# A change to a kernel

A Trainium2 kernel in raw Bass. Each change is traced through the code before it is run; then its result is given, and at the end why.

## The inputs

From the reference program:

~~~python
kernel_name = 'mk_audio_tower_d2_tok_audfeat256_r4_ff097e'
~~~

The reference program's inputs, by name, type and shape:

~~~text
x: float32 [16, 4, 256]
L0_tok_W1: float32 [64, 4]
L0_tok_b1: float32 [64]
L0_tok_W2: float32 [64, 64]
L0_tok_b2: float32 [64]
L0_tok_W3: float32 [64, 4]
L0_tok_b3: float32 [64]
L0_tok_W4: float32 [64, 64]
L0_tok_b4: float32 [64]
L0_attn_Wq: float32 [64, 64]
L0_attn_Wk: float32 [64, 64]
L0_attn_Wv: float32 [64, 64]
L0_attn_w_mlp: float32 [32]
L0_attn_b_mlp: float32 [1]
L0_ffn_router_w: float32 [8, 64]
L0_ffn_w1: float32 [8, 64, 64]
L0_ffn_b1: float32 [8, 64]
L0_ffn_w2: float32 [8, 64, 64]
L0_ffn_b2: float32 [8, 64]
L1_attn_time_w: float32 [512]
L1_attn_time_mix_k: float32 [1, 1, 64]
L1_attn_time_mix_v: float32 [1, 1, 64]
L1_attn_time_mix_r: float32 [1, 1, 64]
L1_attn_Wk: float32 [64, 64]
L1_attn_Wv: float32 [64, 64]
L1_attn_Wr: float32 [64, 64]
L1_attn_Wo: float32 [64, 64]
L1_ffn_W_gat: float32 [64, 16]
L1_ffn_att_src: float32 [4, 4]
L1_ffn_att_dst: float32 [4, 4]
L1_ffn_b_gat: float32 [16]
L1_ffn_ln_gamma: float32 [16]
L1_ffn_ln_beta: float32 [16]
L1_ffn_W1: float32 [4, 64, 128]
L1_ffn_b1: float32 [4, 128]
L1_ffn_W2: float32 [4, 128, 64]
L1_ffn_b2: float32 [4, 64]
L1_ffn_edge_index: int32 [2, 262144]
~~~

## The kernel

This version passes the check below. Parts that the changes do not touch are left out, as marked.

~~~python
import concourse.bass as bass
from concourse import mybir
from contextlib import ExitStack
P = 128
def audio_tower(nc, t):
    f32 = mybir.dt.float32
    ALU = mybir.AluOpType
    ACT = mybir.ActivationFunctionType
    AX = mybir.AxisListType
    ds = bass.ds
    NB, L, D = 8, 256, 64
    COLS = NB * L
    CH = 512
    NCH = COLS // CH
    TILES = COLS // P
    STEPS = 8
    G = 2
    NG = 2 * G
    QT = 32
    TPP = L // QT
    NR = 16
    E = 8
    EPS = 1e-5
    BIG = 1e30
    E1, HEADS = 4, 4
    f16, i32 = mybir.dt.float16, mybir.dt.int32
    NE = 262144
    EPP = NE // P
    GEN = EPP
    M = 4096
    NQ = M // P
    COUNT_IN = 16
    HT = 32
    XC = 104
    XT = 2 * XC
    RC = 16
    WL = 192
    GR, GS = 4, 56
    QG = NQ // GR
    ARENA = 34200
    K_MAX, K_SUM = 26, 20
    ctx = ExitStack()
    with ctx:
        def sb(name, shape, dt=f32):
            return ctx.enter_context(nc.sbuf_tensor(name, shape, dt))
        def sem(name):
            return ctx.enter_context(nc.semaphore(name))
        ps = ctx.enter_context(nc.psum_tensor("ps", [P, 8, CH], f32))
        arena = sb("arena", [P, ARENA])
        off = [0]
        def carve(shape, dt=f32):
            n = 1
            for d in shape:
                n *= d
            words = n * (2 if dt == f16 else 4) // 4
            a = arena[:, off[0]:off[0] + words]
            off[0] += words
            assert off[0] <= ARENA, off[0]
            a = a if dt == f32 else a.bitcast(dt)
            names = "abcd"[:len(shape)]
            if len(shape) > 1:
                a = a.rearrange("p (%s) -> p %s" % (" ".join(names), " ".join(names)), **dict(zip(names, shape)))
            return a
        h, dev, sq, nrm = [carve([COLS]) for _ in range(4)]
        x_sb = carve([COLS])[0:8]
        wt_sb = sb("wt_sb", [8, 2 * P])
        w_sb = sb("w_sb", [P, t["wmat"].shape[1]])
        c_sb = sb("c_sb", [P, t["cols"].shape[1]])
        slide = sb("slide", [P, 60])
        eye = sb("eye", [P, P])
        dyn = sb("dyn", [P, 8])
        rstd_t = sb("rstd_t", [P, 2 * TILES])
        a_sb = carve([COLS])
        up = carve([2, NB, L + 2])
        dn = carve([2, NB, L + 2])
        AFTER_TOK = [off[0]]
        q_sb = a_sb
        k_sb = dn[:, :, :, :].rearrange("p a b l -> p (a b l)")[:, 0:COLS]
        nq_sb, nk_sb = dev, sq
        v_sb = carve([TILES, P])
        relu = carve([NR, L])
        sc = sb("sc", [P, 2, L])
        st = sb("st", [P, 2, 4])
        vp = sb("vp", [P, 2, P])
        pT = sb("pT", [P, 2, 2, P])
        ao = sb("ao", [P, P])
        router = sb("router", [P, 16])
        moe_w = sb("moe_w", [P, 2, E, P])
        moe_b2 = sb("moe_b2", [16, P])
        pick = sb("pick", [16, E, P])
        rank_w = sb("rank_w", [P, E])
        lg, eq, s1, l2, s2 = [carve([2 * TILES, E]) for _ in range(5)]
        m1, mr = sb("m1", [P, 2 * TILES]), sb("mr", [P, 2 * TILES])
        cmbF = carve([COLS])[0:16]
        gbuf = carve([2, CH])
        gs = carve([2, CH])
        rk_raw = sb("rk_raw", [P, 3, P])
# ... lines 98 to 105 left out
        rw = carve([2, 2, L])
        off[0] = 4 * COLS
        hg, num, gtmp = [carve([NQ, 16]) for _ in range(3)]
        a_self, a_dst, a_top, a_y, den, e_self, e_alias, aliased = [carve([NQ, HEADS]) for _ in range(8)]
# ... lines 110 to 113 left out
        GATH_AT = [off[0]]
# ... lines 115 to 117 left out
        pn = carve([GR, QG, GS])
        T1_AT = [off[0]]
        t1 = carve([HEADS, QG, GS])
        t2 = carve([4, QG, GS])
# ... lines 122 to 127 left out
        outY = carve([TILES, 2, D])
        c_mask = arena[:, GATH_AT[0]:GATH_AT[0] + NQ * P].rearrange("p (q e) -> p q e", q=NQ)
        assert GATH_AT[0] + NQ * P <= T1_AT[0]
        c_pick = arena[:, COLS:COLS + NQ * P].rearrange("p (q e) -> p q e", q=NQ)
        c_diag = outY.rearrange("p t h f -> p (t h f)")[:, 0:6 * P].rearrange("p (r e) -> p r e", r=6)
        c_rhs = outY.rearrange("p t h f -> p (t h f)")[:, 6 * P:6 * P + NQ * 20].rearrange("p (q v) -> p q v", q=NQ)
        c_hot = outY.rearrange("p t h f -> p (t h f)")[:, 6 * P + NQ * 20:7 * P + NQ * 20]
        d_lo, d_hi = sb("d_lo", [P, EPP], f16), sb("d_hi", [P, EPP], f16)
        iota_x = sb("iota_x", [P, 64, HT], f16)[:, :, :]
        off[0] = COLS
        hot_lo = [carve([64, HT], f16) for _ in range(2)]
        hot_hi = [carve([64, HT], f16) for _ in range(2)]
        assert off[0] <= 3 * COLS
        off[0] = COLS
        e_src, e_dst, e_lo = [carve([EPP], i32) for _ in range(3)]
        assert off[0] <= 4 * COLS
        e_key = a_sb
        off[0] = AFTER_TOK[0]
        e_q, e_tmp = carve([EPP], i32), carve([EPP])
        off[0] = AFTER_TOK[0]
        hot = carve([XT, P], f16)
        off[0] = COLS
        slot_hot = [carve([2, WL], f16) for _ in range(4)]
        x_key = carve([XT])
# ... lines 152 to 157 left out
        hot_off = carve([XT // RC, P], f16)
        assert off[0] <= 4 * COLS
        w_gat = sb("w_gat", [P, 32])
        grow = sb("grow", [P, 5, 16])
# ... lines 162 to 166 left out
        table = nc.dram_tensor("gat_table", (M, 16), f32, kind="Internal").ap()
        q1f = sb("q1f", [P, GR * GS])
        table2 = nc.dram_tensor("gat_dst_table", (M, 8), f32, kind="Internal").ap()
# ... lines 170 to 189 left out
        hsb = sb("hsb", [64, 2, 64])
        nd = sb("nd", [P, NQ])
        s_key = sb("s_key", [P, GR, GS])
        s_idx = sb("s_idx", [P, GR * GS], i32)
        bad = sb("bad", [P, 4])
        W = {n: w_sb[:, i * P:(i + 1) * P] for i, n in enumerate(
            ["tok2", "tok4", "q", "k", "v", "mean"])}
        C = {n: c_sb[:, i:i + 1] for i, n in enumerate(["b1", "b2", "b3", "b4", "b_mlp", "mixk", "mixv", "mixr"] + ["moe_b1_%d" % e for e in range(E)])}
        s_w = sem("weights_loaded")
        s_c = sem("edge_constants_loaded")
        s_x = sem("x_loaded")
        dve_done = sem("dve_done")
        recip_done = sem("recip_done")
        vp_ready = sem("vp_ready")
        bias_ready, tok_a, tok_mm, tok_sum, tok_relu, tok_out_mm, h_tok = [sem(n) for n in (
            "bias_ready", "tok_a", "tok_mm", "tok_sum", "tok_relu", "tok_out_mm", "h_tok")]
        ln_mean, ln_dev, ln_sq, ln_var, ln_std, ln_rstd, ln_spread, ln_out = [
            sem("ln_" + n) for n in ("mean", "dev", "sq", "var", "std", "rstd", "spread", "out")]
        qk_mm, qk_copied, v_mm, v_copied = sem("qk_mm"), sem("qk_copied"), sem("v_mm"), sem("v_copied")
        relu_dve, relu_act, relu_used = sem("relu_dve"), sem("relu_act"), sem("relu_used")
        score_mm, score_read, max_ready, exp_ready, prob_ready = [sem(n) for n in (
            "score_mm", "score_read", "max_ready", "exp_ready", "prob_ready")]
        prob_T, pT_copied, pv_mm, ao_copied, ao_T, h_attn = [sem(n) for n in (
            "prob_T", "pT_copied", "pv_mm", "ao_copied", "ao_T", "h_attn")]
        lg_mm, ex_in, ex_done, cmb_ready, cmb_T, cmb_copied = [sem(n) for n in (
            "lg_mm", "ex_in", "ex_done", "cmb_ready", "cmb_T", "cmb_copied")]
        moe_hid, moe_bc, moe_gelu, moe_scaled, moe_used, moe_acc, h_moe = [sem(n) for n in (
            "moe_hid", "moe_bc", "moe_gelu", "moe_scaled", "moe_used", "moe_acc", "h_moe")]
        rk_scaled, rk_mm, rk_clip, rk_exp, rk_kv, rk_sums, rk_r, rk_sig, rk_gated, rk_y, h_rwkv = [sem(n) for n in (
            "rk_scaled", "rk_mm", "rk_clip", "rk_exp", "rk_kv", "rk_sums", "rk_r", "rk_sig", "rk_gated", "rk_y", "h_rwkv")]
        s_w2 = sem("late_weights_loaded")
        s_w3 = sem("last_weights_loaded")
        flag_in, flag_all, flag_ready, dve_tail, dve_live, gs_in, gs_out = [sem(n) for n in (
            "flag_in", "flag_all", "flag_ready", "dve_tail", "dve_live", "gs_in", "gs_out")]
        c_loaded, c_keyed, c_gathered, c_diagonal, c_rows, c_chain, c_tabled, c_table_written = [sem(n) for n in (
            "c_loaded", "c_keyed", "c_gathered", "c_diagonal", "c_rows", "c_chain", "c_tabled", "c_table_written")]
        c_free, c_paced, c_finished = sem("c_free"), sem("c_paced"), sem("c_finished")
        c_exp_in, c_exp_out, c_operands, c_summed = [sem(n) for n in ("c_exp_in", "c_exp_out", "c_operands", "c_summed")]
        gathered = [sem("gathered%d" % g) for g in range(GR)]
        gat_mm, hg_ready, hc_loaded, table_written, ge_in, ge_out, f_hid, f_gelu, f_out, f_copied, ones_ready = [sem(n) for n in (
            "gat_mm", "hg_ready", "hc_loaded", "table_written", "ge_in", "ge_out", "f_hid", "f_gelu", "f_out", "f_copied", "ones_ready")]
        outT_mm, outT_copied, s_out = sem("outT_mm"), sem("outT_copied"), sem("s_out")
        block = ctx.enter_context(nc.Block())
        out_v = t["out"].rearrange("(h b) l f -> h (b l) f", h=2).rearrange("h (t p) f -> p t h f", p=P)
        def ch(x, c):
            return x[:, c * CH:(c + 1) * CH]
        def seqs(x, k, c, off):
            return x[:, k, 2 * c:2 * c + 2, off:off + L]
        def seq_ps(b):
            return ps[:, b, :].rearrange("p (b l) -> p b l", b=2)
        LN_IN = [(h_tok, lambda c: c + 1), (h_attn, lambda c: 4 * (c + 1)), (h_moe, lambda c: c + 1),
                 (h_rwkv, lambda c: 2 * (c + 1))]
        def normed(k, c):
            return seqs(up, 0, c, 1) if k == 2 else ch(nrm, c)
        def cols2(x, k):
            return x.rearrange("p (b l) -> p b l", b=2) if k == 2 else x
        ON_ACT = [int(e % 5 in (1, 3)) for e in range(QT)]
        N_ACT = sum(ON_ACT)
        N_DVE = QT - N_ACT
        BEFORE = [sum(ON_ACT[:e]) for e in range(QT)]
        def query(e):
            return 8 * (e % 4) + e // 4
        def relu_free(eng, T, e):
            if isinstance(T, int):
                if T * QT + e - NR + 1 > 0:
                    eng.wait_ge(relu_used, T * QT + e - NR + 1)
            else:
                eng.wait_ge(relu_used, T * QT + (e - NR + 1))
        def wait(eng, s, v):
            if not isinstance(v, int) or v > 0:
                eng.wait_ge(s, v)
        e_loaded, e_digits, e_hot, e_hot_used, e_count, e_hsb, e_nd, e_nd_mm = [sem(n) for n in (
            "e_loaded", "e_digits", "e_hot", "e_hot_used", "e_count", "e_hsb", "e_nd", "e_nd_mm")]
        x_hot, x_count, x_cnt, x_off, x_slot, x_slot_used, x_routed, e_iota, e_done = [sem(n) for n in (
            "x_hot", "x_count", "x_cnt", "x_off", "x_slot", "x_slot_used", "x_routed", "e_iota", "e_done")]
        def live_edges_by_column(dve):
            ts, tt, stt = nc.vector.tensor_scalar, nc.vector.tensor_tensor, nc.vector.scalar_tensor_tensor
            att_s = grow[:, 0, :]
            PER = [K_MAX, K_SUM]
            base = [0, GEN * K_MAX + 8]
            def chained(pas, t_):
                n = [0]
                def link(ins):
                    n[0] += 1
                    ins.then_inc(c_chain, 1)
                    dve.wait_ge(c_chain, t_ * PER[pas] + (base[pas] + n[0]))
                return link, n
# ... lines 277 to 289 left out
            def source_scores(link, out_):
                link(tt(c_t[:, :], c_g[:, :], att_s, ALU.mult))
                link(nc.vector.reduce_sum(out_, c_t[:, :].rearrange("p (h e) -> p h e", h=HEADS), AX.X))
            nc.vector.memset(c_f[:, 3:4], 0.0).then_inc(c_free, 1)
            with dve.Fori(0, GEN) as t_:
                link, n = chained(0, t_)
                decode(link, 0, t_)
                dve.wait_ge(c_gathered, (t_ + 1) * 16)
                source_scores(link, c_v[:, 0:4])
                link(nc.vector.tensor_copy(c_v[:, 4:6], c_f[:, 1:3]))
                tt(c_diag, eye[:, :].unsqueeze(1).to_broadcast([P, 6, P]), c_v[:, :].unsqueeze(2).to_broadcast([P, 6, P]),
                   ALU.mult).then_inc(c_diagonal, 1)
                dve.wait_ge(c_rows, t_ + 1)
# ... lines 303 to 308 left out
                for hd in range(HEADS):
                    row = ps[:, hd // 3, (hd % 3) * P:(hd % 3 + 1) * P]
                    link(tt(c_pick, c_mask, row.unsqueeze(1).to_broadcast([P, NQ, P]), ALU.add))
                    link(nc.vector.reduce_max(c_top[:, :], c_pick, AX.X))
                    link(tt(a_top[:, :, hd], a_top[:, :, hd], c_top[:, :], ALU.max))
                assert n[0] == K_MAX, n[0]
            n = [GEN * K_MAX]
            def link(ins):
                n[0] += 1
                ins.then_inc(c_chain, 1)
                dve.wait_ge(c_chain, n[0])
            link(tt(a_y, a_top, a_dst, ALU.add))
            link(stt(a_top.rearrange("p q h -> p (q h)"), a_y.rearrange("p q h -> p (q h)"), 0.2,
                     a_y.rearrange("p q h -> p (q h)"), ALU.mult, ALU.max))
            link(nc.vector.memset(num, 0.0))
            link(nc.vector.memset(den, 0.0))
# ... lines 325 to 328 left out
            nc.vector.memset(c_row[:, 1, :], 0.0).then_inc(c_tabled, 1)
            with dve.Fori(0, GEN) as t_:
                link, n = chained(1, t_)
                decode(link, 1, t_)
# ... lines 333 to 335 left out
                link(tt(e4, e4, c_d[:, 0:4], ALU.add))
                link(stt(e4, e4, 0.2, e4, ALU.mult, ALU.max))
                link(tt(e4, e4, c_d[:, 4:8], ALU.subtract))
                ts(e4, e4, 0.0, None, ALU.min).then_inc(c_exp_in, 1)
# ... lines 340 to 353 left out
        def attend_and_mix(dve, link):
            ts, tt, stt = nc.vector.tensor_scalar, nc.vector.tensor_tensor, nc.vector.scalar_tensor_tensor
            att_s, att_d, b_gat, gamma, beta = [grow[:, j, :] for j in range(5)]
            def nodes(x):
                return x.unsqueeze(1).to_broadcast([P, NQ, 16])
            def q4(x):
                return x.rearrange("p q (h e) -> p q h e", h=HEADS)
            def flat(x, s_="p q f -> p (q f)"):
                return x.rearrange(s_)
# ... lines 363 to 388 left out
            def link_live(ins):
                nl[0] += 1
                ins.then_inc(dve_live, 1)
                dve.wait_ge(dve_live, nl[0])
            with dve.If(over < 1):
                for g in range(GR):
                    G_ = gath[:, g * GS:(g + 1) * GS, :]
                    S_ = g_src[:, g * GS:(g + 1) * GS, :]
# ... lines 397 to 407 left out
                    def over_w(x):
                        return x[:, qs, :].rearrange("p q h -> p h q").unsqueeze(3).to_broadcast([P, HEADS, QG, GS])
# ... lines 410 to 422 left out
            def link_tail(ins):
                nt[0] += 1
                ins.then_inc(dve_tail, 1)
                dve.wait_ge(dve_tail, nt[0])
# ... lines 427 to 457 left out
            def over_e1(x):
                return x.unsqueeze(2).to_broadcast([P, NQ, E1])
# ... lines 460 to 462 left out
            def first1(x, largest, pick_out):
                link_tail(tt(te, x, over_e1(largest), ALU.is_equal))
                link_tail(tt(te, te, ranks1, ALU.mult))
                link_tail(nc.vector.reduce_max(tmr, te, AX.X))
                link_tail(tt(pick_out, te, over_e1(tmr), ALU.is_equal))
# ... lines 468 to 485 left out
        def edges_dve(dve, link):
# ... lines 487 to 542 left out
            for t_ in range(XT):
                if t_ >= 4:
                    dve.wait_ge(x_slot_used, t_ - 3)
                for j, x in enumerate((x_A, x_B)):
                    ins = ts(slot_hot[t_ % 4][:, j, :], idxW[:, :], x_rank[:, t_:t_ + 1], x[:, t_:t_ + 1], ALU.is_equal, ALU.mult)
                ins.then_inc(x_slot, 1)
# ... lines 549 to 551 left out
            for g in range(GR):
# ... lines 553 to 555 left out
                for j in range(GS // 8):
                    k8 = s_key[:, g, 8 * j:8 * j + 8]
                    link(nc.vector.max(k8, l_g))
                    link(nc.vector.match_replace(l_g, k8, l_g, 0.0))
                link(nc.vector.reduce_max(bad[:, 2 + (g > 0):3 + (g > 0)], l_g, AX.X))
                if g:
                    link(tt(bad[:, 2:3], bad[:, 2:3], bad[:, 3:4], ALU.max))
            link(ts(flag[:, 0:1], bad[:, 1:2], -float(WL), None, ALU.add))
            link(tt(flag[:, 0:1], flag[:, 0:1], bad[:, 0:1], ALU.max))
            tt(flag[:, 0:1], flag[:, 0:1], bad[:, 2:3], ALU.max).then_inc(flag_in, 1)
            dve.wait_ge(flag_all, 1)
            link(ts(flag[:, 1:2], flag[:, 1:2], 0.0, 1.0, ALU.max, ALU.min))
            nc.vector.tensor_copy(flag_i[:, :], flag[0:1, 1:2]).then_inc(flag_ready, 1)
            flat = s_key[:, :, :].rearrange("p g s -> p (g s)")
# ... lines 570 to 574 left out
        STEPS_C = (EPP // HT - COUNT_1) // COUNT_IN
        def alias_hots(dve, n):
            if n >= 2:
                dve.wait_ge(e_hot_used, n - 1)
            for dst, d in ((hot_lo[n % 2], d_lo), (hot_hi[n % 2], d_hi)):
                ins = nc.vector.tensor_tensor(dst, d[:, n * HT:(n + 1) * HT].unsqueeze(1).to_broadcast([P, 64, HT]),
                                              iota_x, ALU.is_equal)
            ins.then_inc(e_hot, 1)
        def count_aliases(pe, m):
            pe.wait_ge(e_hot, m + 1)
            for j in range(HT):
                ins = nc.tensor.matmul(ps[0:64, 6, 0:64], hot_lo[m % 2][:, :, j], hot_hi[m % 2][:, :, j],
                                       start=(m in (0, COUNT_1) and j == 0),
                                       stop=(m in (COUNT_1 - 1, EPP // HT - 1) and j == HT - 1))
            ins.then_inc(e_hot_used, 1)
        def edges_places(pe):
# ... lines 591 to 599 left out
            LOW, ONES = cst[:, 1, :], cst[:, 2, :]
            mm(ps[:, 6, 0:P], LOW, cnt_sb[:, 0, :], start=True, stop=True)
            mm(ps[:, 7, 0:P], ONES, cnt_sb[:, 0, :], start=True, stop=False)
            mm(ps[:, 7, 0:P], LOW, cnt_sb[:, 1, :], start=False, stop=True)
            mm(ps[:, 4, 0:P], ONES, cnt_sb[:, 0, :], start=True, stop=False)
            mm(ps[:, 4, 0:P], ONES, cnt_sb[:, 1, :], start=False, stop=True).then_inc(x_off, 1)
        def edges_routes(pe):
            mm = nc.tensor.matmul
            for t_ in range(XT):
                pe.wait_ge(x_slot, t_ + 1)
                ins = mm(ps[:, 5, 0:2 * WL], hot[:, t_, :], slot_hot[t_ % 4].rearrange("p a b -> p (a b)"),
                         start=(t_ == 0), stop=(t_ == XT - 1))
                ins.then_inc(x_slot_used, 1)
            pe.wait_ge(x_slot_used, XT)
            mm(ps[0:32, 4, 256:257], eye[:, 0:32], eye[:, 0:1], start=True, stop=True).then_inc(x_routed, 1)
        def load_column(act, pas, t_):
            act.wait_ge(c_free, t_ + (pas * GEN + 1))
            for dst, k in ((c_src, 0), (c_dst, 1)):
                act.dma_start(dst[:, :], edge_cols[k][:, ds(t_, 1)], allow_slow_non_contiguous=True).then_inc(c_loaded, 16)
        edge_cols = t["edges"].rearrange("a (p k) -> a p k", p=P)
        def gather_live(pool):
            for w_ in range(GR * GS):
                nc.gpsimd.indirect_dma_start(gath[:, w_, :], None, table,
                                                 bass.IndirectOffsetOnAxis(ap=s_idx[:, w_:w_ + 1], axis=0)).then_inc(gathered[w_ // GS], 16)
        @block.gpsimd
        def _(pool):
            nc.gpsimd.iota(idx128[:, :], [[1, P]], base=0, channel_multiplier=0, allow_small_or_imprecise_dtypes=True).then_inc(e_iota, 1)
            nc.gpsimd.iota(idxW[:, :], [[1, WL]], base=0, channel_multiplier=0, allow_small_or_imprecise_dtypes=True).then_inc(e_iota, 1)
            nc.gpsimd.iota(idxXT[:, :], [[1, XT]], base=0, channel_multiplier=0, allow_small_or_imprecise_dtypes=True).then_inc(e_iota, 1)
            nc.gpsimd.iota(iota_x, [[1, 64], [0, HT]], base=0, channel_multiplier=0, allow_small_or_imprecise_dtypes=True).then_inc(e_iota, 1)
            nc.gpsimd.memset(c_w[:, :], 0.0).then_inc(c_paced, 1)
            nc.gpsimd.iota(lane_id[:, :], [[1, 1]], base=0, channel_multiplier=1, allow_small_or_imprecise_dtypes=True).then_inc(e_iota, 1)
            nc.gpsimd.iota(idxQ[:, :], [[1, NQ]], base=0, channel_multiplier=0, allow_small_or_imprecise_dtypes=True).then_inc(e_iota, 1)
            pool.wait_ge(flag_in, 1)
            nc.gpsimd.partition_all_reduce(flag[:, 1:2], flag[:, 0:1], P, bass.bass_isa.ReduceOp.max).then_inc(flag_all, 1)
            pool.wait_ge(e_done, 1)
            pool.wait_ge(flag_ready, 1)
            pool.wait_ge(table_written, 16)
            over = pool.value_load(flag_i[0:1, 0:1], min_val=0, max_val=1)
            with pool.If(over < 1):
                gather_live(pool)
            with pool.Else():
                with pool.Fori(0, GEN) as t_:
                    pool.wait_ge(c_paced, t_ + 1)
                    pool.wait_ge(c_keyed, t_ + 1)
                    nc.gpsimd.tensor_tensor(c_w[:, 1:2], c_w[:, 0:1], c_w[:, 0:1], ALU.add).then_inc(c_paced, 1)
                    nc.gpsimd.indirect_dma_start(c_g[:, :], None, table,
                                                 bass.IndirectOffsetOnAxis(ap=c_si[:, 0:1], axis=0)).then_inc(c_gathered, 16)
                pool.wait_ge(c_table_written, 16)
                with pool.Fori(0, GEN) as t_:
                    pool.wait_ge(c_paced, t_ + (GEN + 1))
                    pool.wait_ge(c_keyed, t_ + (GEN + 1))
                    nc.gpsimd.tensor_tensor(c_w[:, 1:2], c_w[:, 0:1], c_w[:, 0:1], ALU.add).then_inc(c_paced, 1)
                    nc.gpsimd.indirect_dma_start(c_g[:, :], None, table,
                                                 bass.IndirectOffsetOnAxis(ap=c_si[:, 0:1], axis=0)).then_inc(c_gathered, 16)
                    nc.gpsimd.indirect_dma_start(c_d[:, :], None, table2,
                                                 bass.IndirectOffsetOnAxis(ap=c_di[:, 0:1], axis=0)).then_inc(c_gathered, 16)
        @block.sync
        def _(sp):
            edge = t["edges"].rearrange("a (p k) -> a p k", p=P)
            sp.dma_start(c_sb[:, :], t["cols"]).then_inc(s_w, 16)
            sp.dma_start(slide[:, :], t["slide"]).then_inc(s_w, 16)
            sp.dma_start(x_sb[:, :], t["x"]).then_inc(s_x, 16)
            sp.dma_start(wt_sb[:, :], t["wtok"]).then_inc(s_x, 16)
# ... lines 664 to 683 left out
            sp.wait_ge(table_written, 16)
            sp.dma_start(hc, table[M - 1:M, :].to_broadcast([P, 16])).then_inc(hc_loaded, 16)
            sp.wait_ge(flag_ready, 1)
            over = sp.value_load(flag_i[0:1, 0:1], min_val=0, max_val=1)
            with sp.If(over < 1):
                sp.nop()
            with sp.Else():
                sp.wait_ge(c_tabled, 1)
                sp.dma_start(table2.rearrange("(q p) f -> p q f", p=P), c_tab[:, :, :]).then_inc(c_table_written, 16)
# ... lines 693 to 697 left out
        def _(dve):
            n = [0]
            def link(ins):
                n[0] += 1
                ins.then_inc(dve_done, 1)
                dve.wait_ge(dve_done, n[0])
# ... lines 704 to 716 left out
            def layernorm(k):
                for c in range(NCH):
                    dve.wait_ge(ln_mean, NCH * k + c + 1)
                    nc.vector.tensor_tensor(ch(dev, c), ch(h, c), ps[:, c, :], ALU.subtract).then_inc(ln_dev, 1)
                dve.wait_ge(ln_std, k + 1)
                nc.vector.reciprocal(rstd_t[:, :], rstd_t[:, :]).then_inc(ln_rstd, 1)
                for c in range(NCH):
                    dve.wait_ge(ln_spread, NCH * k + c + 1)
                    nc.vector.tensor_tensor(normed(k, c), cols2(ch(dev, c), k), cols2(ps[:, 4 + c, :], k), ALU.mult).then_inc(ln_out, 1)
            layernorm(0)
            for j in range(4):
                dve.wait_ge(v_mm, j + 1)
                nc.vector.tensor_copy(v_sb[:, 4 * j:4 * j + 4, :],
                                      ps[:, 4 + j, :].rearrange("p (t f) -> p t f", t=4)).then_inc(v_copied, 1)
            dve.wait_ge(qk_copied, 16)
            def softmax_max(T, par):
                dve.wait_ge(relu_used, T * QT + QT)
                nc.vector.tensor_scalar(sc[:, par, :], ps[:, par, 0:L], C["b_mlp"], 0.0,
                                        ALU.add, ALU.max).then_inc(score_read, 1)
                dve.wait_ge(score_read, T + 1)
                nc.vector.reduce_max(st[:, par, 0:1], sc[:, par, :], AX.X, negate=True).then_inc(max_ready, 1)
            def softmax_scale(T, par):
                dve.wait_ge(exp_ready, T + 1)
                nc.vector.reciprocal(st[:, par, 2:3], st[:, par, 1:2]).then_inc(recip_done, 1)
                dve.wait_ge(recip_done, T + 1)
                nc.vector.tensor_scalar(sc[:, par, :], sc[:, par, :], st[:, par, 2:3], None,
                                        ALU.mult).then_inc(prob_ready, 1)
            def add_out(u):
                dve.wait_ge(ao_T, u + 1)
                hs = h[:, ds(u * P, P)]
                nc.vector.tensor_tensor(hs, hs, ps[:, 5, 0:P], ALU.add).then_inc(h_attn, 1)
            def pair_of_batches(pair, first):
                for k in range(TPP):
                    T = pair * TPP + k
                    last = not (first and k == 0)
                    for e in range(QT):
                        if not ON_ACT[e]:
                            relu_free(dve, T, e)
                            nc.vector.tensor_scalar(relu[:, e % NR, :], nk_sb[:, ds(pair * L, L)],
                                                    nq_sb[:, ds(pair * L + (k * QT + query(e)), 1)], 0.0,
                                                    ALU.subtract, ALU.max).then_inc(relu_dve, 1)
                        if e == 10 and last:
                            softmax_max(T - 1, (k + 1) % 2)
                        if e == 24 and last:
                            softmax_scale(T - 1, (k + 1) % 2)
                        if e == 6 and k % 4 == 3 and not (first and k == 3):
                            add_out(pair * 2 + (k // 4 - 1))
            pair_of_batches(0, True)
            with dve.Fori(1, NB) as pair:
                pair_of_batches(pair, False)
            softmax_max(NB * TPP - 1, 1)
            softmax_scale(NB * TPP - 1, 1)
            add_out(TILES - 1)
            layernorm(1)
            dve.wait_ge(s_w2, 9 * 16)
            NT = 2 * TILES
            def over_e(x):
                return x[:, :].unsqueeze(2).to_broadcast([P, NT, E])
            ranks = rank_w[:, :].unsqueeze(1).to_broadcast([P, NT, E])
            dve.wait_ge(lg_mm, 1)
            link(nc.vector.tensor_copy(lg[:, :, :].rearrange("p t e -> p (t e)"), ps[:, 7, 0:NT * E]))
            link(nc.vector.reduce_max(m1[:, :], lg[:, :, :], AX.X))
            nc.vector.tensor_tensor(l2[:, :, :], lg[:, :, :], over_e(m1), ALU.subtract).then_inc(ex_in, 1)
            def first_of_the_largest(x, largest, pick_out):
                link(nc.vector.tensor_tensor(eq[:, :, :], x[:, :, :], over_e(largest), ALU.is_equal))
                link(nc.vector.tensor_tensor(eq[:, :, :], eq[:, :, :], ranks, ALU.mult))
                link(nc.vector.reduce_max(mr[:, :], eq[:, :, :], AX.X))
                link(nc.vector.tensor_tensor(pick_out[:, :, :], eq[:, :, :], over_e(mr), ALU.is_equal))
# ... lines 785 to 815 left out
            def time_values(b):
                bank = ps[:, b % 4, :].rearrange("p (k w f) -> p k w f", k=2, w=2)
                dve.wait_ge(rk_mm, b + 1)
                wait(dve, rk_sums, b - 1)
                nc.vector.tensor_scalar(kT[:, b % 2, :, :], bank[:, :, 0, :], -60.0, 30.0,
                                        ALU.max, ALU.min).then_inc(rk_clip, 1)
                dve.wait_ge(rk_exp, b + 1)
                nc.vector.tensor_tensor(kvT[:, b % 2, :, :], kT[:, b % 2, :, :], bank[:, :, 1, :],
                                        ALU.mult).then_inc(rk_kv, 1)
            def gate(b):
                dve.wait_ge(rk_sums, b + 1)
                dve.wait_ge(rk_sig, b // 2 + 1)
                wait(dve, rk_y, b - 1)
                link(nc.vector.reciprocal(rw[:, b % 2, 0, :], ps[:, 4 + b % 2, 0:L]))
                link(nc.vector.tensor_tensor(rw[:, b % 2, 0, :], rw[:, b % 2, 0, :], ps[:, 4 + b % 2, L:2 * L], ALU.mult))
                nc.vector.tensor_tensor(rw[:, b % 2, 1, :], rw[:, b % 2, 0, :], sig[:, b * L:(b + 1) * L],
                                        ALU.mult).then_inc(rk_gated, 1)
            def add_y(b):
                dve.wait_ge(rk_y, b + 1)
                hs = h[:, b * L:(b + 1) * L]
                nc.vector.tensor_tensor(hs, hs, ps[:, 7, 0:L], ALU.add).then_inc(h_rwkv, 1)
            for b in range(NB + 2):
                if b < NB:
                    time_values(b)
                if 1 <= b <= NB:
                    gate(b - 1)
                if b >= 2:
# ... lines 843 to 845 left out
        def copy_y(act, n):
            hh, c, e = n // (NCH * E1), n // E1 % NCH, n % E1
            act.wait_ge(f_out, n + 1)
            y = yb.rearrange("p (t h e) f -> p t h e f", h=2, e=E1)[:, 4 * c:4 * c + 4, hh, e, :]
            act.activation(y, ps[:, 2 + n % 2, 0:4 * D].rearrange("p (t f) -> p t f", t=4), ACT.Copy).then_inc(f_copied, 1)
        @block.scalar
        def _(act):
# ... lines 853 to 857 left out
            for s in range(1, STEPS):
                for c in range(NCH):
                    for d, x in enumerate((up, dn)):
                        act.wait_ge(tok_mm, (s - 1) * 8 + 2 * c + d + 1)
                        act.activation(seqs(x, s % 2, c, 1), seq_ps((2 * c + d) % 4), ACT.Relu, bias=dyn[:, 0:1]).then_inc(tok_relu, 1)
# ... lines 863 to 865 left out
            def layernorm(k):
                for c in range(NCH):
                    act.wait_ge(ln_dev, NCH * k + c + 1)
                    act.activation(ch(sq, c), ch(dev, c), ACT.Square).then_inc(ln_sq, 1)
                act.wait_ge(ln_var, k + 1)
                act.activation(rstd_t[:, :], ps[:, 4, 0:2 * TILES], ACT.Sqrt, bias=dyn[:, 3:4]).then_inc(ln_std, 1)
            layernorm(0)
            for c in range(NCH):
                for d, (x, nx) in enumerate(((q_sb, nq_sb), (k_sb, nk_sb))):
                    act.wait_ge(qk_mm, 2 * c + d + 1)
                    act.activation(ch(x, c), ps[:, (2 * c + d) % 4, :], ACT.Copy).then_inc(qk_copied, 1)
                    act.activation(ch(nx, c), ps[:, (2 * c + d) % 4, :], ACT.Copy, scale=-1.0).then_inc(qk_copied, 1)
            act.wait_ge(qk_copied, 16)
            act.wait_ge(v_copied, 4)
            def softmax_exp(T, par):
                act.wait_ge(max_ready, T + 1)
                act.activation(sc[:, par, :], sc[:, par, :], ACT.Exp, bias=st[:, par, 0:1],
                               accum_out=st[:, par, 1:2]).then_inc(exp_ready, 1)
            def copy_pT(T, par):
                act.wait_ge(prob_T, T + 1)
                act.activation(pT[:, par, :, :].rearrange("p k j -> p (k j)"), ps[:, 4, 0:2 * P],
                               ACT.Copy).then_inc(pT_copied, 1)
            def copy_ao(u):
                act.wait_ge(pv_mm, 4 * u + 4)
                act.activation(ao[:, :], ps[:, 6, 0:P], ACT.Copy).then_inc(ao_copied, 1)
            def pair_of_batches(pair, first):
                for k in range(TPP):
                    T = pair * TPP + k
                    for e in range(QT):
                        if ON_ACT[e]:
                            relu_free(act, T, e)
                            act.activation(relu[:, e % NR, :], k_sb[:, ds(pair * L, L)], ACT.Relu,
                                           bias=q_sb[:, ds(pair * L + (k * QT + query(e)), 1)],
                                           scale=-1.0).then_inc(relu_act, 1)
                        if e == 4 and not (first and k < 2):
                            copy_pT(T - 2, k % 2)
                        if e == 12 and k % 4 == 2 and not (first and k == 2):
                            copy_ao(pair * 2 + (k // 4 - 1))
                        if e == 14 and k == 2:
                            wait(act, pv_mm, pair * TPP)
                            act.activation(vp[:, :, :], v_sb[:, ds(pair * 2, 2), :], ACT.Copy).then_inc(vp_ready, 1)
                        if e == 16 and not (first and k == 0):
                            softmax_exp(T - 1, (k + 1) % 2)
            pair_of_batches(0, True)
            with act.Fori(1, NB) as pair:
                pair_of_batches(pair, False)
            T = NB * TPP
            copy_pT(T - 2, 0)
# ... lines 914 to 927 left out
            for c in range(NCH):
                act.wait_ge(rk_r, c + 1)
                act.activation(ch(sig, c), ps[:, 6, :], ACT.Sigmoid).then_inc(rk_sig, 1)
            for b in range(NB):
                act.wait_ge(rk_clip, b + 1)
                act.activation(kT[:, b % 2, :, :], kT[:, b % 2, :, :], ACT.Exp).then_inc(rk_exp, 1)
# ... lines 934 to 947 left out
            over = act.value_load(flag_i[0:1, 0:1], min_val=0, max_val=1)
            with act.If(over < 1):
                for g in range(GR):
                    act.wait_ge(ge_in, g + 1)
                    act.activation(t1, t1, ACT.Exp).then_inc(ge_out, 1)
            with act.Else():
                with act.Fori(0, GEN) as t_:
                    load_column(act, 0, t_)
                with act.Fori(0, GEN) as t_:
                    load_column(act, 1, t_)
                    act.wait_ge(c_exp_in, t_ + 1)
# ... lines 959 to 966 left out
        def _(pe):
# ... lines 968 to 972 left out
            for s in range(1, STEPS):
                for c in range(NCH):
                    for d, x in enumerate((up, dn)):
                        i = (s - 1) * 8 + 2 * c + d
                        b = i % 4
                        pe.wait_ge(tok_relu, i + 5 if i >= 4 else 2 * i + 2)
                        mm(ps[:, b, :], wt_sb[:, 0:P], ch(x_sb, c), start=True, stop=False)
                        mm(seq_ps(b), W["tok2"], seqs(x, (s - 1) % 2, c, 2 * d), start=False, stop=True).then_inc(tok_mm, 1)
                if s == STEPS - 3:
                    pe.wait_ge(s_c, 48)
                    edges_places(pe)
            pe.wait_ge(tok_relu, STEPS * 8)
            for c in range(NCH):
                o = ps[:, c, :].rearrange("p (b l) -> p b l", b=2)
                mm(ps[:, c, :], wt_sb[:, P:2 * P], ch(x_sb, c), start=True, stop=False)
                mm(o, W["tok4"], seqs(up, (STEPS - 1) % 2, c, 0), start=False, stop=False)
                mm(o, W["tok4"], seqs(dn, (STEPS - 1) % 2, c, 2), start=False, stop=True).then_inc(tok_out_mm, 1)
            edges_routes(pe)
            pe.wait_ge(e_done, 1)
            def layernorm(k):
# ... lines 993 to 1000 left out
                for c in range(NCH):
                    for i in range(4 * c, 4 * c + 4):
                        for hh in range(2):
                            ins = mm(ps[hh * D:(hh + 1) * D, 4 + c, (i % 4) * P:(i % 4 + 1) * P],
                                     rstd_t[:, 2 * i + hh:2 * i + hh + 1].to_broadcast([P, D]), eye[:, :], start=True, stop=True)
                    ins.then_inc(ln_spread, 1)
            layernorm(0)
            for c in range(NCH):
                pe.wait_ge(ln_out, c + 1)
                for d, w in enumerate(("q", "k")):
                    n = 2 * c + d
                    if n >= 4:
                        pe.wait_ge(qk_copied, 2 * (n - 4) + 2)
                    mm(ps[:, n % 4, :], W[w], ch(nrm, c), start=True, stop=True).then_inc(qk_mm, 1)
            for j in range(4):
                for i in range(4):
                    ins = mm(ps[:, 4 + j, i * P:(i + 1) * P], nrm[:, (4 * j + i) * P:(4 * j + i + 1) * P], W["v"],
                             start=True, stop=True)
                ins.then_inc(v_mm, 1)
            pe.wait_ge(qk_copied, 16)
            pe.wait_ge(v_copied, 4)
            def scores(T, pair, k):
                wait(pe, score_read, T - 1)
                nd, na = 0, 0
                for e in range(QT):
                    if ON_ACT[e]:
                        na += 1
                        pe.wait_ge(relu_act, T * N_ACT + na)
                    else:
                        nd += 1
                        pe.wait_ge(relu_dve, T * N_DVE + nd)
                    j, r = e % 4, e // 4
                    ins = mm(ps[32 * j:32 * j + 32, k % 2, 0:L], slide[:, 28 - 4 * r:60 - 4 * r],
                             relu[:, e % NR, :], start=(r == 0), stop=(r == 7))
                    ins.then_inc(relu_used, 1)
            def transposes(T, par):
                wait(pe, prob_ready, T + 1)
                wait(pe, pT_copied, T)
                for kb in range(2):
                    ins = nc.tensor.transpose(ps[:, 4, kb * P:(kb + 1) * P], sc[:, par, kb * P:(kb + 1) * P], eye[:, :])
                ins.then_inc(prob_T, 1)
            def values(T, pair, k):
                pe.wait_ge(pT_copied, T + 1)
                if k == 0:
                    pe.wait_ge(vp_ready, pair + 1)
                if k % 4 == 0:
                    wait(pe, ao_copied, T // 4 if isinstance(T, int) else pair * 2 + k // 4)
                s = k % 4
                for g in range(NG):
# ... lines 1050 to 1055 left out
            def out_T(u):
                pe.wait_ge(ao_copied, u + 1)
                wait(pe, h_attn, u)
                nc.tensor.transpose(ps[:, 5, 0:P], ao[:, :], eye[:, :]).then_inc(ao_T, 1)
            def pair_of_batches(pair, first):
                for k in range(TPP):
                    T = pair * TPP + k
                    scores(T, pair, k)
                    if not (first and k == 0):
                        transposes(T - 1, (k + 1) % 2)
                    if not (first and k < 2):
                        values(T - 2, pair if k >= 2 else pair - 1, (k - 2) % TPP)
                    if k % 4 == 2 and not (first and k == 2):
                        out_T(pair * 2 + (k // 4 - 1))
            pair_of_batches(0, True)
            with pe.Fori(1, NB) as pair:
                pair_of_batches(pair, False)
            T = NB * TPP
            transposes(T - 1, 1)
            values(T - 2, NB - 1, TPP - 2)
            values(T - 1, NB - 1, TPP - 1)
            out_T(TILES - 1)
            layernorm(1)
# ... lines 1079 to 1089 left out
            def expert_out(m):
                c, e = m // E, m % E
                pe.wait_ge(moe_scaled, m + 1)
                if e == 0:
                    wait(pe, h_moe, c - 1)
                mm(ps[:, 4 + c % 2, :], moe_w[:, 1, e, :], gs[:, m % 2, :], start=(e == 0), stop=False).then_inc(moe_used, 1)
                if e == E - 1:
                    mm(ps[:, 4 + c % 2, :], moe_b2[:, :], ch(cmbF, c), start=False, stop=True).then_inc(moe_acc, 1)
            pe.wait_ge(cmb_copied, NCH)
            for m in range(NCH * E):
# ... lines 1100 to 1113 left out
            def keys_values(b):
                wait(pe, rk_kv, b - 3)
                for kb in range(2):
                    for prev in range(2):
                        o = 1 - prev + kb * P
                        ins = mm(ps[:, b % 4, kb * 2 * P:(kb + 1) * 2 * P], up[:, 0, b, o:o + P],
                                 rk_w[:, prev, 0:2, :].rearrange("p w f -> p (w f)"), start=(prev == 0), stop=(prev == 1))
                ins.then_inc(rk_mm, 1)
            def receptance(c):
                wait(pe, rk_sig, c)
                for prev in range(2):
                    ins = mm(seq_ps(6), rk_w[:, prev, 2, :], seqs(up, 0, c, 1 - prev), start=(prev == 0), stop=(prev == 1))
                ins.then_inc(rk_r, 1)
            def sums(b):
                pe.wait_ge(rk_kv, b + 1)
                wait(pe, rk_gated, b - 1)
                for j, (x, w) in enumerate(((kT, tri), (kvT, tw))):
                    for kb in range(2):
                        ins = mm(ps[:, 4 + b % 2, j * L:(j + 1) * L], x[:, b % 2, kb, :], w[:, kb, :],
                                 start=(kb == 0), stop=(kb == 1))
                ins.then_inc(rk_sums, 1)
            def project(b):
                pe.wait_ge(rk_gated, b + 1)
                wait(pe, h_rwkv, b)
                mm(ps[:, 7, 0:L], wo_sb[:, :], rw[:, b % 2, 1, :], start=True, stop=True).then_inc(rk_y, 1)
# ... lines 1139 to 1154 left out
            def expert(n):
                e = n % E1
                wait(pe, f_copied, n - 1)
                mm(ps[:, 2 + n % 2, 0:4 * D].rearrange("p (t f) -> p t f", t=4), ones1[:, :],
                   b2r[:, e, :].unsqueeze(1).to_broadcast([1, 4, D]), start=True, stop=False)
                pe.wait_ge(f_gelu, n + 1)
                for j in range(4):
                    ins = mm(ps[:, 2 + n % 2, j * D:(j + 1) * D], g1[:, n % 2, j * P:(j + 1) * P], w2s[:, e, :],
                             start=False, stop=(j == 3))
                ins.then_inc(f_out, 1)
# ... lines 1165 to 1187 left out
            with pe.Else():
# ... lines 1189 to 1200 left out
                pe.wait_ge(c_finished, 1)
            pe.wait_ge(h_rwkv, NB)
            for i in range(TILES):
                nc.tensor.transpose(ps[:, i // 4, (i % 4) * P:(i % 4 + 1) * P], h[:, i * P:(i + 1) * P],
                                    eye[:, :]).then_inc(outT_mm, 1)
_OUTS = [((16, 256, 64), "float32")]
def kernel(**inputs):
# ... lines 1208 to 1213 left out
    def diag(w):
        a, b = w.shape
        o = np.zeros((2 * a, 2 * b), f32)
        o[:a, :b] = w
        o[a:, b:] = w
        return o
    def twice(v):
        return np.concatenate([v, v]).reshape(128, 1)
# ... lines 1222 to 1240 left out
    arrays["rank_w"] = np.tile(np.arange(8, 0, -1).astype(f32), (128, 1))
# ... lines 1242 to 1248 left out
    slide = np.zeros((128, 60), f32)
# ... lines 1250 to 1256 left out
    arrays["grow"] = np.tile(np.concatenate(rows), (128, 1))
# ... lines 1258 to 1268 left out
    t = {k: nc.dram_tensor("in_" + k, a.shape, _mybir.dt.from_np(a.dtype), kind="ExternalInput").ap() for k, a in arrays.items()}
    for n, (shape, dtype) in enumerate(_OUTS):
        t["out"] = nc.dram_tensor("out_0", shape, _mybir.dt.from_np(np.dtype(dtype)), kind="ExternalOutput").ap()
# ... lines 1272 to 1275 left out
~~~

## The check

Each version is built for the chip and then run in the instruction-level simulator with its race detector on. The run must end, and the outputs must be finite and agree with the reference within bounds. A version can fail by a data race, a semaphore race, a deadlock, NaN or inf, wrong values, a read of memory that it has not written, or a refusal by the build. The simulator fills memory that was never written with NaN and refuses most reads of bytes that still belong to an earlier tile.

## Change 1, to the kernel above

~~~diff
--- before.py
+++ after.py
@@ -19,6 +19,7 @@
     QT = 32
     TPP = L // QT
     NR = 16
+    N_POOL = 6
     E = 8
     EPS = 1e-5
     BIG = 1e30
@@ -69,6 +70,8 @@
         slide = sb("slide", [P, 60])
         eye = sb("eye", [P, P])
         dyn = sb("dyn", [P, 8])
+        bias_q = sb("bias_q", [P, NB * TPP])
+        g_w = sb("g_w", [P, 2])
         rstd_t = sb("rstd_t", [P, 2 * TILES])
         a_sb = carve([COLS])
         up = carve([2, NB, L + 2])
@@ -79,6 +82,7 @@
         nq_sb, nk_sb = dev, sq
         v_sb = carve([TILES, P])
         relu = carve([NR, L])
+        maxes = arena[:, off[0]:off[0] + 2 * N_POOL * L].rearrange("p (t n l) -> p t n l", t=2, n=N_POOL)
         sc = sb("sc", [P, 2, L])
         st = sb("st", [P, 2, 4])
         vp = sb("vp", [P, 2, P])
@@ -207,6 +211,7 @@
             sem("ln_" + n) for n in ("mean", "dev", "sq", "var", "std", "rstd", "spread", "out")]
         qk_mm, qk_copied, v_mm, v_copied = sem("qk_mm"), sem("qk_copied"), sem("v_mm"), sem("v_copied")
         relu_dve, relu_act, relu_used = sem("relu_dve"), sem("relu_act"), sem("relu_used")
+        max_pool, bias_q_mm, bias_q_ready = sem("max_pool"), sem("bias_q_mm"), sem("bias_q_ready")
         score_mm, score_read, max_ready, exp_ready, prob_ready = [sem(n) for n in (
             "score_mm", "score_read", "max_ready", "exp_ready", "prob_ready")]
         prob_T, pT_copied, pv_mm, ao_copied, ao_T, h_attn = [sem(n) for n in (
@@ -243,10 +248,10 @@
             return seqs(up, 0, c, 1) if k == 2 else ch(nrm, c)
         def cols2(x, k):
             return x.rearrange("p (b l) -> p b l", b=2) if k == 2 else x
-        ON_ACT = [int(e % 5 in (1, 3)) for e in range(QT)]
-        N_ACT = sum(ON_ACT)
-        N_DVE = QT - N_ACT
-        BEFORE = [sum(ON_ACT[:e]) for e in range(QT)]
+        MAKER = "VAVGAVAVGVAVAGVAVAGVAVAGVVAVAGVV"
+        ON_POOL = [e for e in range(QT) if MAKER[e] == "G"]
+        N_ACT, N_DVE = MAKER.count("A"), MAKER.count("V")
+        assert len(MAKER) == QT and {e % 4 for e in ON_POOL} == set(range(4))
         def query(e):
             return 8 * (e % 4) + e // 4
         def relu_free(eng, T, e):
@@ -632,6 +637,21 @@
             nc.gpsimd.iota(idxQ[:, :], [[1, NQ]], base=0, channel_multiplier=0, allow_small_or_imprecise_dtypes=True).then_inc(e_iota, 1)
             pool.wait_ge(flag_in, 1)
             nc.gpsimd.partition_all_reduce(flag[:, 1:2], flag[:, 0:1], P, bass.bass_isa.ReduceOp.max).then_inc(flag_all, 1)
+            nc.gpsimd.memset(g_w[:, :], 0.0)
+            pool.wait_ge(qk_copied, 16)
+            def pair_of_batches(pair, first):
+                for k in range(TPP):
+                    T = pair * TPP + k
+                    if not (first and k < 2):
+                        pool.wait_ge(relu_used, T * QT - QT)
+                        nc.gpsimd.tensor_tensor(g_w[:, 1:2], g_w[:, 0:1], g_w[:, 0:1], ALU.add)
+                    for m, e in enumerate(ON_POOL):
+                        nc.gpsimd.tensor_tensor(maxes[:, k % 2, m, :], nk_sb[:, ds(pair * L, L)],
+                                                nq_sb[:, ds(pair * L + (k * QT + query(e)), 1)].to_broadcast([P, L]),
+                                                ALU.max).then_inc(max_pool, 1)
+            pair_of_batches(0, True)
+            with pool.Fori(1, NB) as pair:
+                pair_of_batches(pair, False)
             pool.wait_ge(e_done, 1)
             pool.wait_ge(flag_ready, 1)
             pool.wait_ge(table_written, 16)
@@ -729,9 +749,11 @@
                 nc.vector.tensor_copy(v_sb[:, 4 * j:4 * j + 4, :],
                                       ps[:, 4 + j, :].rearrange("p (t f) -> p t f", t=4)).then_inc(v_copied, 1)
             dve.wait_ge(qk_copied, 16)
+            dve.wait_ge(bias_q_mm, 1)
+            link(nc.vector.tensor_scalar(bias_q[:, :], ps[:, 5, 0:NB * TPP], C["b_mlp"], None, ALU.add))
             def softmax_max(T, par):
                 dve.wait_ge(relu_used, T * QT + QT)
-                nc.vector.tensor_scalar(sc[:, par, :], ps[:, par, 0:L], C["b_mlp"], 0.0,
+                nc.vector.tensor_scalar(sc[:, par, :], ps[:, par, 0:L], bias_q[:, ds(T, 1)], 0.0,
                                         ALU.add, ALU.max).then_inc(score_read, 1)
                 dve.wait_ge(score_read, T + 1)
                 nc.vector.reduce_max(st[:, par, 0:1], sc[:, par, :], AX.X, negate=True).then_inc(max_ready, 1)
@@ -750,7 +772,7 @@
                     T = pair * TPP + k
                     last = not (first and k == 0)
                     for e in range(QT):
-                        if not ON_ACT[e]:
+                        if MAKER[e] == "V":
                             relu_free(dve, T, e)
                             nc.vector.tensor_scalar(relu[:, e % NR, :], nk_sb[:, ds(pair * L, L)],
                                                     nq_sb[:, ds(pair * L + (k * QT + query(e)), 1)], 0.0,
@@ -892,7 +914,7 @@
                 for k in range(TPP):
                     T = pair * TPP + k
                     for e in range(QT):
-                        if ON_ACT[e]:
+                        if MAKER[e] == "A":
                             relu_free(act, T, e)
                             act.activation(relu[:, e % NR, :], k_sb[:, ds(pair * L, L)], ACT.Relu,
                                            bias=q_sb[:, ds(pair * L + (k * QT + query(e)), 1)],
@@ -1019,19 +1041,26 @@
                 ins.then_inc(v_mm, 1)
             pe.wait_ge(qk_copied, 16)
             pe.wait_ge(v_copied, 4)
+            for e in ON_POOL:
+                j, r = e % 4, e // 4
+                own = [x for x in ON_POOL if x % 4 == j]
+                ins = mm(ps[32 * j:32 * j + 32, 5, 0:NB * TPP], slide[:, 28 - 4 * r:60 - 4 * r], q_sb[:, query(e)::QT],
+                         start=(e == own[0]), stop=(e == own[-1]))
+            ins.then_inc(bias_q_mm, 1)
             def scores(T, pair, k):
                 wait(pe, score_read, T - 1)
-                nd, na = 0, 0
                 for e in range(QT):
-                    if ON_ACT[e]:
-                        na += 1
-                        pe.wait_ge(relu_act, T * N_ACT + na)
+                    tile = relu[:, e % NR, :]
+                    if MAKER[e] == "A":
+                        pe.wait_ge(relu_act, T * N_ACT + MAKER[:e + 1].count("A"))
+                    elif MAKER[e] == "V":
+                        pe.wait_ge(relu_dve, T * N_DVE + MAKER[:e + 1].count("V"))
                     else:
-                        nd += 1
-                        pe.wait_ge(relu_dve, T * N_DVE + nd)
+                        pe.wait_ge(max_pool, T * N_POOL + MAKER[:e + 1].count("G"))
+                        tile = maxes[:, k % 2, ON_POOL.index(e), :]
                     j, r = e % 4, e // 4
                     ins = mm(ps[32 * j:32 * j + 32, k % 2, 0:L], slide[:, 28 - 4 * r:60 - 4 * r],
-                             relu[:, e % NR, :], start=(r == 0), stop=(r == 7))
+                             tile, start=(r == 0), stop=(r == 7))
                     ins.then_inc(relu_used, 1)
             def transposes(T, par):
                 wait(pe, prob_ready, T + 1)
~~~

### Trace

1. Hunks in order.
 - `N_POOL = 6`.
 - New SBUF `bias_q` [128, 64] and `g_w` [128, 2].
 - View `maxes` [2, 6, 256] in the arena after `relu`, without advancing `off`.
 - Semaphores `max_pool`, `bias_q_mm`, `bias_q_ready`.
 - `MAKER` replaces `ON_ACT`.
 - Pool: `memset(g_w)`, a wait on `qk_copied`, a loop of `max` operations and dummy adds on `g_w`.
 - DVE: reads PSUM bank 5 into `bias_q`; `softmax_max` uses `bias_q[:, ds(T, 1)]`.
 - DVE and ACT select by `MAKER`.
 - PE: six matmuls into bank 5, and `scores` takes six operands from `maxes`.

2. The schedule string. G stands at 3, 8, 13, 18, 23, 29, six places matching `N_POOL`. A stands at 1, 4, 6, 10, 12, 15, 17, 20, 22, 26, 28, so `N_ACT` = 11. V fills the other 15. The sum is 32 and the residues of G modulo 4 are 3, 0, 1, 2, 3, 1, so the assert holds.

3. Is the algebra kept? DVE makes max(-k + q, 0). Pool makes max(-k, -q), which equals that minus q. The missing term is the weighted q. PE adds `slide[...]` times `q_sb[:, query(e)::QT]`. Column T of that slice is 32T + query(e), the same column the relu producers read. The slice has 2048 / 32 = 64 columns, and `bias_q` has `NB * TPP` = 64. Values agree.

4. Bank 5 accumulation. The e order is 3, 8, 13, 18, 23, 29. Quadrant 3 starts at 3 and stops at 23; quadrant 1 starts at 13 and stops at 29; quadrants 0 and 2 hold one matmul each. The Trainium skill (PSUM page) says a starting matmul clears only the bank times the quadrants it writes, so these interleaved groups do not disturb each other. Every row of each 32-row block is written, so all of `bias_q` is defined.

5. Who else uses bank 5? V's result there is copied before PE passes `pe.wait_ge(v_copied, 4)`, ahead of the six matmuls. DVE waits `bias_q_mm`, reads, and links. The next PE writer is `out_T(0)` at k = 6, behind scores that wait on `relu_dve` increments made after that read. DVE's read is ordered on both sides.

6. Arena space for `maxes`. Five COLS carves through `x_sb` end at 10240, `a_sb` at 12288, `up` at 16416, `dn` at 20544, `v_sb` at 22592, `relu` at 26688. `maxes` takes 3072 words, ending at 29760, below 34200. The old `hot` occupies 20544 to 33856. PE reads it in `edges_routes` before the QK matmuls, and Pool waits `qk_copied` 16, so that reuse is ordered. `lg` and its neighbours overlay `maxes` later, after DVE's last `softmax_max` has waited for all 2048 `relu_used`. Parts of lines 98 to 127, and lines 664 to 683, are left out, so DMA targets there cannot be examined.

7. Reuse of a `maxes` slot. At T = 2 Pool waits `relu_used` 32, all of T = 0. At T = 9 it waits 256, all through T = 7. At T = 63 it waits 1984, all through T = 61. Parity slot T - 2 is therefore free. PE waits `max_pool` at 6T + 1 through 6T + 6, reaching 384 at the end, the exact production count.

8. Relu slots. `relu_free` still counts every e, and PE increments `relu_used` for every e including G. Skipping a slot at G cannot release another early. `relu_dve` reaches 15 per tile and `relu_act` 11, matching the thresholds.

9. Could the new Pool dependency close a cycle? Pool at T needs PE through T - 2. PE at T needs Pool at T. DVE's `softmax_max(T - 1)` at e = 10 needs PE through T - 1, and ACT at e = 16 needs that maximum. PE's `scores(T)` needs `score_read` T - 1 beforehand. No cycle appears. Before its loop Pool waits `flag_in` and does the reduction; DVE waits on that reduction inside `edges_dve`, only partly printed. `hg` sits at 4 * COLS, over bytes holding q and k, so the delayed gathers belong after attention anyway.

10. Operands. Pool's tensors are all fp32 SBUF, a legal memory for it. Its reads of `nk_sb` and `nq_sb` follow all 16 copies, and LayerNorm 1 overwrites `dev` after PE has consumed 384 Pool products. `bias_q` is written under a linked DVE operation before any use as a scalar. SBUF growth is 264 bytes per partition plus padding at most.

11. The dummy scratch `g_w`. `nc.gpsimd.memset(g_w[:, :], 0.0)` has no increment. At T = 2 the add reads `g_w[:, 0:1]` after `relu_used` 32; those increments required `max_pool` completions from Pool instructions behind the memset. The passing code relies on a later increment covering an earlier operation too, as with the two `slot_hot` writes and one `x_slot`. That read is covered.

12. The next adds. Each add writes `g_w[:, 1:2]` and carries no increment. The add at T = 3 waits `relu_used` 64, meaning PE finished T = 1, which required `max_pool` 12. Those products precede the T = 2 add in Pool's stream, so this wait proves nothing about it. At T = 4 the wait is 96, proving Pool's T = 2 maxima and the T = 2 add, but not the T = 3 add. Each adjacent pair is a write after a write to the same 128 words with no completion wait between.

13. Does Pool's queue order close it? The GPSIMD page says consecutive Pool instructions are no barrier between cores; each core does its own share in turn. Here each core rewrites only its own partitions, so silicon data would be harmless. The skill does not say whether the race detector accepts queue order for a write after a write. The sibling `c_w` add is written with `pool.wait_ge(c_paced, t_ + 1)` and `.then_inc(c_paced, 1)`, a semaphore with no other printed waiter, whose evident effect is to order exactly this memset and these adds.

14. Weighing. Arithmetic, slots, bank 5 and counts hold. The remaining fault is the unchained repeated write of `g_w[:, 1:2]`, first reached at T = 3. It exists on every schedule as an unordered pair, though the detector may tolerate same-engine writes. The forecast is a data race, with a pass as the main alternative.

Verdict before the run: it fails with a data race (chance of passing: 42 in 100).

### Result

The version was refused by the build.

~~~text
AssertionError: tensor_tensor on nc.gpsimd: max with in0 dt.float32, in1 dt.float32 and out dt.float32 has no Pool-engine datapath: with a floating-point out the Pool engine runs only pow, or add, subtract and mult on floating-point inputs (neuron-cc: NCC_IBIR766 "the Pool engine only supports pow/add/subtract/mult for float TensorTensor", or NCC_IXCG966 / NCC_IXCG083 when in0 is a 32- or 64-bit integer); use nc.vector.tensor_tensor
  line 1301, in kernel: audio_tower(nc, t)
  line 629, in audio_tower: @block.gpsimd
  line 652, in _: pair_of_batches(0, True)
  line 649, in pair_of_batches: nc.gpsimd.tensor_tensor(maxes[:, k % 2, m, :], nk_sb[:, ds(pair * L, L)],
~~~

## Trying a fix

The message says Pool has no datapath for a floating-point `tensor_tensor` with `ALU.max`; it permits pow, add, subtract and mult. Change 1 issues that maximum into `maxes` with float32 `nk_sb` and a broadcast column of `nq_sb`; the call in `pair_of_batches(0, True)` stops the build. Step 10 checked memory and dtype, not the operation. The other printed Pool `tensor_tensor` calls use add. This repair keeps max(-k, -q) on Pool, and `bias_q` still supplies the missing q. The broadcast second tensor is one value per partition, so `tensor_scalar` expresses the same maximum. Separately, steps 12 and 13 leave the repeated `g_w` writes unchained; the unused `bias_q_ready` can order them as `c_paced` orders `c_w`.

~~~diff
--- before.py
+++ after.py
@@ -638,5 +638,5 @@
             pool.wait_ge(flag_in, 1)
             nc.gpsimd.partition_all_reduce(flag[:, 1:2], flag[:, 0:1], P, bass.bass_isa.ReduceOp.max).then_inc(flag_all, 1)
-            nc.gpsimd.memset(g_w[:, :], 0.0)
+            nc.gpsimd.memset(g_w[:, :], 0.0).then_inc(bias_q_ready, 1)
             pool.wait_ge(qk_copied, 16)
             def pair_of_batches(pair, first):
@@ -645,8 +645,9 @@
                     if not (first and k < 2):
                         pool.wait_ge(relu_used, T * QT - QT)
-                        nc.gpsimd.tensor_tensor(g_w[:, 1:2], g_w[:, 0:1], g_w[:, 0:1], ALU.add)
+                        pool.wait_ge(bias_q_ready, T - 1)
+                        nc.gpsimd.tensor_tensor(g_w[:, 1:2], g_w[:, 0:1], g_w[:, 0:1], ALU.add).then_inc(bias_q_ready, 1)
                     for m, e in enumerate(ON_POOL):
-                        nc.gpsimd.tensor_tensor(maxes[:, k % 2, m, :], nk_sb[:, ds(pair * L, L)],
-                                                nq_sb[:, ds(pair * L + (k * QT + query(e)), 1)].to_broadcast([P, L]),
+                        nc.gpsimd.tensor_scalar(maxes[:, k % 2, m, :], nk_sb[:, ds(pair * L, L)],
+                                                nq_sb[:, ds(pair * L + (k * QT + query(e)), 1)], None,
                                                 ALU.max).then_inc(max_pool, 1)
             pair_of_batches(0, True)
~~~

The refused form disappears while the operands, maximum and 384 increments stay. The memset gives count 1; the add at T = 2 waits for 1, at T = 3 for 2, and at T = 63 for 62, so every add follows the previous completion. No space is added. The main risk is that the build also refuses a Pool maximum with a per-partition scalar; left-out arena users are a smaller one. A pass is favoured. Chance of passing: 76 in 100.

The patched version passed the check.

The run confirms that the build accepts the Pool maximum as `tensor_scalar` with a direct query column; the patched version was not run on a chip. The patch cures the refusal and keeps Pool's six products per tile. The `bias_q_ready` chain was not tested alone, so its need is not proven; it gives up queuing an add before the previous one completes. Moving the maxima to DVE, as the message suggests, would also remove the refusal, so a repair need not keep them on Pool; it would give up Pool's share.

## Why change 1 failed

The deciding rule comes from the build: an ALU operation is accepted for an engine, an instruction form and the dtypes together, so fp32 operands in SBUF do not by themselves make a Pool instruction legal. Before the change DVE and ACT made every relu product, and the printed Pool `tensor_tensor` calls only added.

On a chip. The build refuses this version, so no program exists and nothing reaches a chip.

The trace in hindsight. Step 10 fell short: "Pool's tensors are all fp32 SBUF, a legal memory for it" is true, but the step took the operation for granted. The contrast with the adds on `c_w` should have raised the question, although the rule itself is in the message.

Steps 12 to 14 forecast a race on `g_w[:, 1:2]`. The missing waits are read correctly, but the build stopped first, so whether the detector objects is not run. The patched version does not have this pattern: each add waits on `bias_q_ready` first, and the memset and the adds increment it.

Step 9 wrongly says that `hg` lies over bytes holding q and k. It occupies words 8192 to 8704, inside the words carved for `x_sb`; q starts at 10240 and k at 16416. The counts of steps 2, 6, 7 and 8 recount correctly.

To carry over. When a change moves elementwise work onto the Pool engine, check the pair of instruction form and ALU operation against what the builder accepts there, not just memory and dtype. Here fp32 `max` was refused as `tensor_tensor` and accepted as `tensor_scalar`.
